# A change to a kernel

A Trainium2 kernel in Tile for eight cores. Each change is traced through the code before it is run; then its result is given, and at the end why.

## The inputs

From the reference program:

~~~python
kernel_name = 'mk_xattn_ffn_d1_seqx_r8_934b3d'
~~~

The reference program's inputs, by name, type and shape, before any split over the cores:

~~~text
x: bfloat16 [64, 64, 128]
ctx_1024: bfloat16 [64, 64, 128]
L0_xattn_Wq: bfloat16 [128, 128]
L0_xattn_bq: bfloat16 [128]
L0_xattn_Wk: bfloat16 [128, 128]
L0_xattn_bk: bfloat16 [128]
L0_xattn_Wv: bfloat16 [128, 128]
L0_xattn_bv: bfloat16 [128]
L0_xattn_Wo: bfloat16 [128, 128]
L0_xattn_bo: bfloat16 [128]
L0_ffn_shared_w1: bfloat16 [256, 128]
L0_ffn_shared_w2: bfloat16 [128, 256]
L0_ffn_expert_w1: bfloat16 [8, 256, 128]
L0_ffn_expert_w2: bfloat16 [8, 128, 256]
L0_ffn_router_w: bfloat16 [8, 128]
L0_ffn_ln_gamma: bfloat16 [128]
L0_ffn_ln_beta: bfloat16 [128]
~~~

## The kernel

This version passes the check below.

~~~python
from contextlib import ExitStack
import numpy as np
import concourse.bass as bass
import concourse.tile as tile
from concourse import mybir
from concourse.masks import make_identity
from concourse.libnrt import PhysicalAddress, get_dma_mask_from_physical, logical_to_physical_core_id
F32 = mybir.dt.float32
BF = mybir.dt.bfloat16
ACT = mybir.ActivationFunctionType
ALU = mybir.AluOpType
AX = mybir.AxisListType
GROUP = [list(range(8))]
ALL8 = ("core_a", "core_b", "hbm")
SCALE = float(8 ** -0.5)
def input_shard_spec():
    return {
        "x": (ALL8, None, None),
        "ctx_1024": (ALL8, None, None),
        "L0_ffn_expert_w1": (ALL8, None, None),
        "L0_ffn_expert_w2": (ALL8, None, None),
        "L0_ffn_shared_w1": (ALL8, None),
        "L0_ffn_shared_w2": (ALL8, None),
    }
def _consts():
    p = np.arange(128)
    mask4 = ((p[:, None] // 8) % 4 == np.arange(4)[None]).astype(np.float32)
    ramp = np.broadcast_to(8.0 - np.arange(8, dtype=np.float32), (128, 8))
    eps = np.broadcast_to(np.array([1e-5, -0.5, -0.5], np.float32), (128, 3))
    rcp = np.broadcast_to(np.array([1 / 128, 1 / 128, 1 / 256, 1 / 256], np.float32), (128, 4)).copy()
    rcp[:32, 3] = 1 / 128
    return np.concatenate([mask4, ramp, eps, rcp], axis=1).astype(np.float32)
def kernel(tc: tile.TileContext, ins: dict, outs: list) -> None:
    nc = tc.nc
    out = outs[0]
    table = nc.inline_tensor(_consts())
    ENG = mybir.EngineType
    with ExitStack() as es:
        cp = es.enter_context(tc.sbuf_pool(name="cp", bufs=1))
        def T(shape, dt, name):
            return cp.tile(shape, dt, name=name)
        xt = T([128, 4, 128], BF, "xt")
        ct = T([128, 4, 128], BF, "ct")
        con = T([128, 19], F32, "con")
        wqkvo = T([128, 4, 128], BF, "wqkvo")
        wn = T([128, 6, 128], BF, "wn")
        cols = T([128, 3], BF, "cols")
        bkf = T([128, 1], F32, "bkf")
        eps1 = T([128, 1], F32, "eps1")
        rows = T([1, 4, 128], BF, "rows")
        rw = T([8, 128], BF, "rw")
        ident = T([128, 128], BF, "ident")
        mask4 = con[:, 0:4]
        ramp = con[:, 4:12]
        mhalf = con[:, 13:15]
        rcp = con[:, 18:19]
        ones = T([1, 256], BF, "ones")
        idle = T([128, 256], BF, "idle")
        vst = T([128, 4, 16, 4, 9], BF, "vst")
        wT = T([128, 3, 128], BF, "wT")
        ctT = T([128, 512], BF, "ctT")
        kT = T([128, 512], BF, "kT")
        qT = T([128, 256], BF, "qT")
        qm = T([128, 4, 512], BF, "qm")
        vc = T([128, 4, 128], BF, "vc")
        woP = T([64, 2, 128], BF, "woP")
        rwT = T([128, 8], BF, "rwT")
        gb = T([128, 3], F32, "gb")
        gam, bet = gb[:, 1:2], gb[:, 2:3]
        st = T([128, 4, 6], F32, "st")
        mv = T([128, 4, 2], F32, "mv")
        rs = T([128, 4], F32, "rs")
        xn = T([128, 4, 128], BF, "xn")
        xnT = T([128, 512], BF, "xnT")
        x1 = T([128, 4, 128], F32, "x1")
        wq = T([128, 6, 128], BF, "wq")
        wmine = T([128, 576], BF, "wmine")
        wall = T([128, 8, 320], BF, "wall")
        wall2 = T([128, 8, 256], BF, "wall2")
        wox = T([128, 2, 8, 8], BF, "wox")
        land = T([128, 8, 2, 256], BF, "land")
        hT = T([128, 512], BF, "hT")
        idxb = T([128, 512], BF, "idxb")
        yo = T([128, 4, 128], BF, "yo")
        st2 = T([128, 4, 6], F32, "st2")
        mv2 = T([128, 4, 2], F32, "mv2")
        vv = T([128, 4], F32, "vv")
        rs2 = T([128, 4], F32, "rs2")
        hn = T([128, 4, 128], BF, "hn")
        lg = T([128, 4, 8], F32, "lg")
        th = T([128, 4, 8], F32, "th")
        tb = T([128, 4, 8], F32, "tb")
        gate = T([128, 4], F32, "gate")
        xs = T([128, 4, 128], F32, "xs")
        sm = T([128, 6], F32, "sm")
        sc = T([128, 4], F32, "sc")
        inv = T([128, 4], F32, "inv")
        wk = es.enter_context(tc.sbuf_pool(name="wk", bufs=2))
        fk = es.enter_context(tc.sbuf_pool(name="fk", bufs=6))
        pA = es.enter_context(tc.psum_pool(name="pA", bufs=4))
        cc = es.enter_context(tc.collective(replica_groups=GROUP, shared_outs=[wall[:], wall2[:], land[:]], sems=4))
        es.enter_context(tc.manual_schedule(engines={ENG.PE, ENG.Activation, ENG.DVE, ENG.Pool, ENG.SP}))
        def tok(ap):
            return ap[:, :, :].rearrange("b s d -> (b s) d").rearrange("(u p sp) d -> p u (sp d)", u=2, p=128)
        def pa(shape, dt, name):
            return pA.tile(shape, dt, name=name, tag="pa")
        nc.scalar.preload_act_table_set("natural_log_exp_and_others")
        make_identity(nc, ident[:])
        nc.vector.memset(idle[:], 0.0)
        nc.vector.memset(eps1[:], 1e-5)
        nc.vector.memset(wn[:, 2:4, :], 0.0)
        nc.sync.dma_start(out=xt[:].rearrange("p (u a) d -> p u (a d)", u=2), in_=tok(ins["x"]))
        nc.sync.dma_start(out=ct[:].rearrange("p (u a) d -> p u (a d)", u=2), in_=tok(ins["ctx_1024"]))
        nc.sync.dma_start(out=wqkvo[:, 0, :], in_=ins["L0_xattn_Wq"][:, :])
        nc.sync.dma_start(out=wqkvo[:, 1, :], in_=ins["L0_xattn_Wk"][:, :])
        nc.sync.dma_start(out=wqkvo[:, 2, :], in_=ins["L0_xattn_Wv"][:, :])
        nc.sync.dma_start(out=wn[:, 0:2, :], in_=ins["L0_ffn_expert_w1"][0].rearrange("(k p) d -> p k d", p=128))
        nc.sync.dma_start(out=wn[0:32, 2, :], in_=ins["L0_ffn_shared_w1"][:, :])
        nc.sync.dma_start(out=wn[32:48, 2:4, :].rearrange("p k f -> p (k f)"), in_=ins["L0_ffn_shared_w2"][:, :])
        nc.sync.dma_start(out=con[:], in_=table[:])
        nc.sync.dma_start(out=wn[:, 4:6, :].rearrange("p k f -> p (k f)"), in_=ins["L0_ffn_expert_w2"][0])
        nc.sync.dma_start(out=wqkvo[:, 3, :], in_=ins["L0_xattn_Wo"][:, :])
        def row(i, n):
            nc.gpsimd.dma_start(out=rows[:, i, :], in_=ins[n][:].rearrange("(o d) -> o d", o=1))
        def col(i, n):
            with nc.allow_non_contiguous_dma(reason="bias columns"):
                nc.gpsimd.dma_start(out=cols[:, i : i + 1], in_=ins[n][:].rearrange("(p o) -> p o", o=1))
        row(0, "L0_xattn_bq")
        col(0, "L0_xattn_bk")
        row(2, "L0_xattn_bv")
        row(3, "L0_xattn_bo")
        col(1, "L0_ffn_ln_gamma")
        col(2, "L0_ffn_ln_beta")
        nc.gpsimd.dma_start(out=rw[:], in_=ins["L0_ffn_router_w"][:, :])
        nc.vector.memset(ones[:], 1.0)
        nc.vector.memset(vst[:], 0.0)
        for b4 in range(4):
            nc.vector.memset(vst[32 * b4 : 32 * b4 + 32, :, :, b4, 8], 1.0)
        es2 = ExitStack()
        pSp = es2.enter_context(tc.psum_pool(name="pS", bufs=2))
        def spin(n):
            d = pSp.tile([128, 2, 512], F32, name="d", tag="s")
            for _ in range(n):
                nc.tensor.matmul(d[:, 0, 0:256], idle[:, 0:128], idle[:])
        def ln1_stats(u):
            for t in (2 * u, 2 * u + 1):
                nc.vector.bn_stats(st[:, t, :], xt[:, t, :])
            for t in (2 * u, 2 * u + 1):
                nc.vector.bn_aggr(mv[:, t, :], st[:, t, :])
        def ln1_rs(u):
            us = slice(2 * u, 2 * u + 2)
            nc.scalar.activation(rs[:, us], mv[:, us, 1], ACT.Ln, bias=eps1[:])
            nc.scalar.activation(rs[:, us], rs[:, us], ACT.Exp, scale=-0.5)
        def ln1_norm(u):
            for t in (2 * u, 2 * u + 1):
                nc.vector.tensor_scalar(xn[:, t, :], xt[:, t, :], mv[:, t, 0:1], rs[:, t : t + 1], ALU.subtract, ALU.mult)
        def xn_trans(u):
            cu = slice(256 * u, 256 * u + 256)
            xps = pa([128, 256], BF, "xps")
            for i in range(2):
                nc.tensor.transpose(xps[:, 128 * i : 128 * i + 128], xn[:, 2 * u + i, :], ident[:])
            nc.vector.tensor_copy(xnT[:, cu], xps[:])
        def q_mm(u, name):
            cu = slice(256 * u, 256 * u + 256)
            q = pa([128, 256], F32, name)
            nc.tensor.matmul(q[:], rows[:, 0, :], ones[:, 0:256], start=True, stop=False)
            nc.tensor.matmul(q[:], wT[:, 0, :], xnT[:, cu], start=False, stop=True)
            return q
        def scores(u, half):
            s = pSp.tile([128, 2, 2, 256], F32, name="s", tag="s")
            for sp in range(2):
                t = 2 * u + sp
                for r2 in range(2):
                    r = 2 * half + r2
                    for b4 in range(4):
                        rr = slice(32 * r, 32 * r + 32)
                        pr = slice(32 * b4, 32 * b4 + 32)
                        q4 = qm[rr, :, :].rearrange("p v (u a b s) -> p v u a b s", u=2, a=2, b=4)[:, :, u, :, b4, :]
                        nc.tensor.matmul(
                            s[pr, r2, sp, :].rearrange("p (v a s) -> p v a s", v=4, a=2),
                            kT[rr, 128 * t + 32 * b4 : 128 * t + 32 * b4 + 32],
                            q4,
                            tile_position=(32 * r, 32 * b4),
                        )
            pe = wk.tile([128, 8, 2, 64], BF, name="pe", tag="pe", bufs=4)
            nc.scalar.activation(
                pe[:].rearrange("p (r v) a q -> p r a v q", r=2),
                s[:].rearrange("p r a (v q) -> p r a v q", v=4),
                ACT.Exp,
                scale=SCALE,
            )
            return pe
        def av(u, half, pe, o_ps):
            for sp in range(2):
                for h8 in range(8):
                    hp, hr = divmod(8 * half + h8, 2)
                    nc.tensor.matmul(o_ps[64 * hr : 64 * hr + 64, hp, :, :], pe[:, h8, sp, :], vst[:, 2 * u + sp, 8 * half + h8, :, :], start=(half == 0 and sp == 0 and h8 < 2), stop=(half == 1 and sp == 1 and h8 >= 6), tile_position=(0, 64 * hr))
        def onorm(o_ps):
            rz = wk.tile([128, 8, 4], F32, name="rz")
            on = wk.tile([128, 4, 8, 8], BF, name="on")
            nc.vector.reciprocal(rz[:], o_ps[:, :, :, 8])
            nc.vector.tensor_tensor(on[:].rearrange("p b h d -> p h b d"), o_ps[:, :, :, 0:8], rz[:].unsqueeze(3).to_broadcast([128, 8, 4, 8]), ALU.mult)
            return on
        def otrans(on, eng):
            tps = pa([128, 4, 128], BF, "tps")
            for b4 in range(4):
                nc.tensor.transpose(tps[0:64, b4, :], on[:, b4, :, :].rearrange("p h d -> p (h d)"), ident[:])
            oT = wk.tile([64, 4, 128], BF, name="oT")
            if eng is nc.vector:
                eng.tensor_copy(oT[:], tps[0:64, :, :])
            else:
                eng.copy(oT[:], tps[0:64, :, :])
            return oT
        def warm(n, d):
            for _ in range(n):
                nc.tensor.matmul(d[:].rearrange("p a b -> p (a b)"), idle[:, 0:128], idle[:])
        def oproj(u, oT, ao):
            for sp in range(2):
                nc.tensor.matmul(ao[:, sp, :], ones[:, 0:128], rows[:, 3, :], start=(sp == 0), stop=False)
            for sp in range(2):
                for hr in range(2):
                    for b4 in range(4):
                        nc.tensor.matmul(ao[32 * b4 : 32 * b4 + 32, sp, :], oT[:, b4, 64 * hr + 32 * sp : 64 * hr + 32 * sp + 32], woP[:, hr, :], start=False, stop=(sp == 1 and hr == 1), tile_position=(0, 32 * b4))
            nc.vector.tensor_tensor(x1[:, 2 * u : 2 * u + 2, :], xt[:, 2 * u : 2 * u + 2, :], ao[:], ALU.add)
        BLK = ((0, 1), (1, 2), (2, 4), (4, 6))
        def sums(lo, hi):
            nc.vector.tensor_reduce(sm[:, lo:hi], wn[:, lo:hi, :], AX.X, ALU.add, apply_absolute_value=True)
        def fold(j):
            nc.vector.tensor_tensor(sm[:, j : j + 1], sm[:, j : j + 1], sm[:, j + 1 : j + 2], ALU.add)
        def scales(j, k, n, mul):
            nc.vector.tensor_scalar(sc[:, k : k + n], sm[:, j : j + n], mul, 1e-5, ALU.mult, ALU.max)
        def invs(lo, hi):
            nc.vector.reciprocal(inv[:, lo:hi], sc[:, lo:hi])
        def quant_a(ks):
            for k in ks:
                lo, hi = BLK[k]
                nc.vector.tensor_scalar(wq[:, lo:hi, :], wn[:, lo:hi, :], inv[:, k : k + 1], 192.0, ALU.mult, ALU.add)
        def quant_b(lo, hi):
            nc.vector.tensor_scalar(wq[:, lo:hi, :], wq[:, lo:hi, :], 193.0, 191.0, ALU.min, ALU.max)
        def quant_c(ks):
            for k in ks:
                lo, hi = BLK[k]
                nc.vector.tensor_scalar(wq[:, lo:hi, :], wq[:, lo:hi, :], 192.0, sc[:, k : k + 1], ALU.subtract, ALU.mult)
        spin(14)
        ln1_stats(0)
        ln1_rs(0)
        ln1_stats(1)
        cps = pa([128, 512], BF, "cps")
        for t in range(4):
            nc.tensor.transpose(cps[:, 128 * t : 128 * t + 128], ct[:, t, :], ident[:])
        nc.scalar.copy(ctT[:], cps[:])
        wps = pa([128, 3, 128], BF, "wps")
        for i in range(3):
            nc.tensor.transpose(wps[:, i, :], wqkvo[:, i, :], ident[:])
        qq = [pa([128, 256], F32, "qa"), pa([128, 256], F32, "qb")]
        for i in range(2):
            nc.tensor.matmul(qq[i][:], rows[:, 0, :], ones[:, 0:256], start=True, stop=False)
        ln1_rs(1)
        ln1_norm(0)
        nc.vector.tensor_copy(wT[:], wps[:])
        xn_trans(0)
        nc.vector.tensor_copy(bkf[:], cols[:, 0:1])
        kps = pSp.tile([128, 2, 512], F32, name="kps", tag="s")
        nc.tensor.matmul(kps[:, 0, :], wT[:, 1, :], ctT[:])
        nc.scalar.activation(kT[:], kps[:, 0, :], ACT.Identity, bias=bkf[:])
        for i in range(2):
            nc.tensor.matmul(qq[i][:], wT[:, 0, :], xnT[:, 0:256], start=False, stop=True)
        ln1_norm(1)
        nc.vector.tensor_scalar(qm[:, 0, 0:256], qq[0][:], mask4[:, 0:1], None, ALU.mult)
        nc.scalar.mul(qm[:, 1, 0:256], qq[1][:], mask4[:, 1:2])
        nc.vector.tensor_scalar(qm[:, 2, 0:256], qq[0][:], mask4[:, 2:3], None, ALU.mult)
        nc.scalar.mul(qm[:, 3, 0:256], qq[1][:], mask4[:, 3:4])
        vps = pa([128, 4, 128], F32, "vps")
        nc.tensor.matmul(vps[:], ones[:, 0:128], rows[:, 2, :].unsqueeze(1).to_broadcast([1, 4, 128]), start=True, stop=False)
        for t in range(4):
            nc.tensor.matmul(vps[:, t, :], ctT[:, 128 * t : 128 * t + 128], wT[:, 2, :], start=False, stop=(t == 3))
        nc.scalar.copy(vc[:], vps[:])
        nc.gpsimd.tensor_copy(wox[:], wqkvo[:, 3, :].rearrange("o (hp hr d) -> o hr hp d", hr=2, d=8))
        for u in range(2):
            for b4 in range(4):
                pr = slice(32 * b4, 32 * b4 + 32)
                nc.gpsimd.tensor_copy(vst[pr, 2 * u : 2 * u + 2, :, b4, 0:8], vc[pr, 2 * u : 2 * u + 2, :].rearrange("p t (h d) -> p t h d", d=8))
        xn_trans(1)
        pe0a = scores(0, 0)
        q1 = pa([128, 256], F32, "q1")
        nc.tensor.matmul(q1[:], rows[:, 0, :], ones[:, 0:256], start=True, stop=False)
        nc.tensor.matmul(q1[:], wT[:, 0, :], xnT[:, 256:512], start=False, stop=True)
        wops = pa([128, 2, 128], BF, "wops")
        for i in range(2):
            nc.tensor.transpose(wops[0:64, i, :], wox[:, i, :, :].rearrange("o h d -> o (h d)"), ident[:])
        pe0b = scores(0, 1)
        sums(0, 4)
        nc.vector.tensor_copy(qT[:], q1[:])
        def mask1(v):
            nc.vector.tensor_scalar(qm[:, v, 256:512], qT[:], mask4[:, v : v + 1], None, ALU.mult)
        fold(2)
        mask1(0)
        scales(0, 0, 2, 1.0 / 128)
        mask1(1)
        scales(2, 2, 1, rcp)
        mask1(2)
        invs(0, 3)
        mask1(3)
        nc.vector.tensor_copy(woP[:], wops[0:64, :, :])
        quant_a((0, 1, 2))
        quant_b(0, 4)
        sums(4, 6)
        o0 = pa([128, 8, 4, 9], F32, "o0")
        av(0, 0, pe0a, o0)
        pe1a = scores(1, 0)
        av(0, 1, pe0b, o0)
        pe1b = scores(1, 1)
        on0 = onorm(o0)
        ao0 = pa([128, 2, 128], F32, "ao")
        warm(4, ao0)
        quant_c((0, 1, 2))
        q_ps = pa([128, 320], BF, "q_ps")
        oT0 = otrans(on0, nc.vector)
        for i in range(2):
            nc.tensor.transpose(q_ps[:, 128 * i : 128 * i + 128], wq[:, i, :], ident[:])
        nc.tensor.transpose(q_ps[:, 256:304], wq[0:48, 2, :], ident[0:48, 0:48])
        nc.tensor.transpose(q_ps[:, 304:320], wq[32:48, 3, :], ident[32:48, 32:48])
        nc.vector.tensor_copy(wmine[:, 0:320], q_ps[:])
        inc_w = cc.remote_dma_broadcast_einops(wall[:, :, 0:320], wmine[:, 0:320], remote_sem=cc.sems[0], repeat="R p f -> S p R f")
        cc.wait_inc(cc.sems[0], inc_w, acquire=[wall[:, :, 0:320]])
        fold(4)
        scales(4, 3, 1, 1.0 / 256)
        invs(3, 4)
        quant_a((3,))
        quant_b(4, 6)
        quant_c((3,))
        oproj(0, oT0, ao0)
        r_ps = pa([128, 256], BF, "r_ps")
        for i in range(2):
            nc.tensor.transpose(r_ps[:, 128 * i : 128 * i + 128], wq[:, 4 + i, :], ident[:])
        nc.scalar.copy(wmine[:, 320:576], r_ps[:])
        inc_v = cc.remote_dma_broadcast_einops(wall2[:], wmine[:, 320:576], remote_sem=cc.sems[3], repeat="R p f -> S p R f")
        cc.wait_inc(cc.sems[3], inc_v, acquire=[wall2[:]])
        def ln2(u):
            us = slice(2 * u, 2 * u + 2)
            for t in (2 * u, 2 * u + 1):
                nc.vector.bn_stats(st2[:, t, :], x1[:, t, :])
            for t in (2 * u, 2 * u + 1):
                nc.vector.bn_aggr(mv2[:, t, :], st2[:, t, :])
            nc.vector.tensor_scalar(vv[:, us], mv2[:, us, 1], 1.0 + 1e-5, 1e-10, ALU.mult, ALU.add)
            if u == 0:
                nc.scalar.activation(rs2[:, us], vv[:, us], ACT.Ln)
                nc.scalar.activation(rs2[:, us], rs2[:, us], ACT.Exp, scale=-0.5)
            else:
                nc.gpsimd.tensor_tensor(rs2[:, us], vv[:, us], mhalf, ALU.pow)
        def hnorm(u):
            cu = slice(256 * u, 256 * u + 256)
            hps = pa([128, 256], BF, "hps")
            for i in range(2):
                t = 2 * u + i
                nc.vector.tensor_scalar(hn[:, t, :], x1[:, t, :], mv2[:, t, 0:1], rs2[:, t : t + 1], ALU.subtract, ALU.mult)
                nc.tensor.transpose(hps[:, 128 * i : 128 * i + 128], hn[:, t, :], ident[:])
            if u == 0:
                nc.vector.tensor_scalar(hT[:, cu], hps[:], gam, bet, ALU.mult, ALU.add)
            else:
                nc.scalar.activation(hT[:, cu], hps[:], ACT.Identity, bias=bet, scale=gam)
        m2s = {}
        def route_a(u):
            us = slice(2 * u, 2 * u + 2)
            cu = slice(256 * u, 256 * u + 256)
            lps = pa([128, 2, 8], F32, "lps")
            for i in range(2):
                nc.tensor.matmul(lps[:, i, :], hT[:, 256 * u + 128 * i : 256 * u + 128 * i + 128], rwT[:])
            mx = wk.tile([128, 2], F32, name="mx")
            eq = wk.tile([128, 2, 8], F32, name="eq")
            m2 = wk.tile([128, 2], BF, name="m2")
            nc.vector.tensor_reduce(mx[:], lps[:], AX.X, ALU.max)
            for i in range(2):
                nc.vector.scalar_tensor_tensor(eq[:, i, :], lps[:, i, :], mx[:, i : i + 1], ramp, ALU.is_ge, ALU.mult)
            nc.vector.tensor_reduce(m2[:], eq[:], AX.X, ALU.max)
            nc.vector.tensor_tensor(lg[:, us, :], lps[:], mx[:].unsqueeze(2).to_broadcast([128, 2, 8]), ALU.subtract)
            m2s[u] = m2
        def route_b(u):
            cu = slice(256 * u, 256 * u + 256)
            m2 = m2s[u]
            ips = pa([128, 256], F32, "ips")
            for i in range(2):
                nc.tensor.matmul(ips[:, 128 * i : 128 * i + 128], m2[:, i : i + 1].to_broadcast([128, 128]), ident[:])
            if u == 0:
                nc.vector.tensor_copy(idxb[:, cu], ips[:])
            else:
                nc.scalar.copy(idxb[:, cu], ips[:])
        def gates_a(u):
            us = slice(2 * u, 2 * u + 2)
            nc.scalar.activation(th[:, us, :], lg[:, us, :], ACT.Tanh, scale=0.5)
        def gates_b(u):
            us = slice(2 * u, 2 * u + 2)
            nc.vector.tensor_scalar(tb[:, us, :], th[:, us, :], -1.0, 1.0, ALU.mult, ALU.add)
            nc.vector.reciprocal(tb[:, us, :], tb[:, us, :])
            nc.vector.scalar_tensor_tensor(tb[:, us, :], th[:, us, :], 1.0, tb[:, us, :], ALU.add, ALU.mult)
            nc.vector.tensor_reduce(gate[:, us], tb[:, us, :], AX.X, ALU.add)
            nc.vector.reciprocal(gate[:, us], gate[:, us])
        es2.close()
        pZ = es.enter_context(tc.psum_pool(name="pZ", bufs=4))
        hms = {}
        hs = {}
        def maskh(u, e, eng=nc.vector):
            cu = slice(256 * u, 256 * u + 256)
            hm = fk.tile([128, 256], BF, name="hm")
            if eng is nc.vector:
                eng.scalar_tensor_tensor(hm[:], idxb[:, cu], float(8 - e), hT[:, cu], ALU.is_equal, ALU.mult)
            else:
                pick = fk.tile([128, 256], BF, name="pick")
                eng.tensor_scalar(pick[:], idxb[:, cu], float(8 - e), None, ALU.is_equal)
                eng.tensor_tensor(hm[:], pick[:], hT[:, cu], ALU.mult)
            hms[u, e] = hm
        def up(u, e):
            cu = slice(256 * u, 256 * u + 256)
            rhs = hms.pop((u, e))[:] if (u, e) in hms else hT[:, cu]
            z = pZ.tile([128, 2, 256], F32, name="z", tag="z")
            for k in range(2):
                if e < 0:
                    for r in range(4):
                        nc.tensor.matmul(z[32 * r : 32 * r + 32, k, :], wall[:, 4 * k + r, 256:288], rhs, tile_position=(0, 32 * r))
                else:
                    nc.tensor.matmul(z[:, k, :], wall[:, e, 128 * k : 128 * k + 128], rhs)
            h1 = fk.tile([128, 2, 256], BF, name="h1")
            nc.scalar.activation(h1[:], z[:], ACT.Silu)
            hs[u, e] = h1
        def postmask(u, e):
            cu = slice(256 * u, 256 * u + 256)
            h1 = hs[u, e]
            nc.vector.scalar_tensor_tensor(h1[:], idxb[:, cu].unsqueeze(1).to_broadcast([128, 2, 256]), float(8 - e), h1[:], ALU.is_equal, ALU.mult)
        def down(u, e, y):
            h1 = hs.pop((u, e))
            for k in range(2):
                w2 = wall[:, :, 288 + 16 * k : 304 + 16 * k] if e < 0 else wall2[:, e, 128 * k : 128 * k + 128]
                for i in range(2):
                    nc.tensor.matmul(y[:, i, :], h1[:, k, 128 * i : 128 * i + 128], w2, start=(e <= 0 and k == 0 and i == 0), stop=(e in (-1, 7) and k == 1 and i == 1))
        def ysum(u, y):
            us = slice(2 * u, 2 * u + 2)
            nc.vector.tensor_tensor(xs[:, us, :], x1[:, us, :], y[:], ALU.add)
        def yout(u, y):
            for i in range(2):
                t = 2 * u + i
                nc.vector.scalar_tensor_tensor(yo[:, t, :], y[:, i, :], gate[:, t : t + 1], xs[:, t, :], ALU.mult, ALU.add)
        ov = out[:, :, :].rearrange("b s d -> (b s) d").rearrange("(r u p sp) d -> p r u (sp d)", r=8, u=2, p=128)
        def send(u):
            src = yo[:, 2 * u : 2 * u + 2, :].rearrange("p a d -> p (a d)")
            for arm in tc.SwitchCoreId([ENG.Pool, ENG.SP], n=128):
                me = arm.logical % 8
                root_lg = arm.logical - me
                root = logical_to_physical_core_id(root_lg, arm.node_id_4, trn_type="TRN2")
                if me == 0:
                    cc.wait_entry_barrier(synchronizes=[land[:]])
                    total = 0
                    for r in range(1, 8):
                        pr = logical_to_physical_core_id(root_lg + r, arm.node_id_4, trn_type="TRN2")
                        total += bin(get_dma_mask_from_physical(pr, root)).count("1")
                    nc.sync.dma_start(out=ov[:, 0, u, :], in_=src)
                    cc.wait_inc(cc.sems[1 + u], total, acquire=[land[:, 1:8, u, :]])
                    nc.sync.dma_start(out=ov[:, 1:8, u, :], in_=land[:, 1:8, u, :])
                else:
                    pad = PhysicalAddress.from_phys(root, node_id=arm.node_id_4)
                    cc.remote_dma(
                        land[:, me, u, :],
                        src,
                        remote_sem=cc.sems[1 + u],
                        pid=pad.pnc,
                        routing_id=pad.rid,
                        dma_engine_mask=get_dma_mask_from_physical(arm.pa.phys, root),
                    )
        seq = [(u, e) for u in range(2) for e in range(-1, 8)]
        G = nc.gpsimd
        side = {
            0: [(maskh, 0, 3, G)],
            1: [(postmask, 0, 0)],
            2: [(maskh, 0, 4), (ln2, 1), (gates_a, 0)],
            3: [(maskh, 0, 5, G), (hnorm, 1)],
            4: [(maskh, 0, 6), (route_a, 1)],
            5: [(maskh, 0, 7, G), (route_b, 1)],
            6: [(gates_b, 0), (maskh, 1, 0)],
            7: [(maskh, 1, 1, G), (gates_a, 1)],
            8: [(maskh, 1, 2)],
            9: [(maskh, 1, 3, G), (gates_b, 1)],
            10: [(maskh, 1, 4)],
            11: [(maskh, 1, 5)],
            12: [(maskh, 1, 6, G)],
            13: [(maskh, 1, 7)],
        }
        ys = {}
        o1 = pa([128, 8, 4, 9], F32, "o1")
        av(1, 0, pe1a, o1)
        av(1, 1, pe1b, o1)
        rps = pa([128, 8], BF, "rps")
        nc.tensor.transpose(rps[:], rw[:], ident[0:8, 0:8])
        ao1 = pa([128, 2, 128], F32, "ao")
        warm(4, ao1)
        ln2(0)
        nc.vector.tensor_copy(rwT[:], rps[:])
        nc.vector.tensor_copy(gb[:], cols[:])
        nc.scalar.preload_act_table_set("silu_and_others")
        on1 = onorm(o1)
        hnorm(0)
        oT1 = otrans(on1, nc.scalar)
        route_a(0)
        up(*seq[0])
        up(*seq[1])
        route_b(0)
        maskh(0, 1)
        maskh(0, 2)
        oproj(1, oT1, ao1)
        for n, (u, e) in enumerate(seq):
            for f, *arg in side.get(n, []):
                f(*arg)
            if n + 2 < len(seq):
                up(*seq[n + 2])
            if e < 0:
                ys[u] = (pa([128, 2, 128], F32, "ysh"), pa([128, 2, 128], F32, "yrt"))
            down(u, e, ys[u][0 if e < 0 else 1])
            if e < 0:
                ysum(u, ys[u][0])
            if e == 7:
                yout(u, ys[u][1])
                send(u)
~~~

## The check

Each version is built for the chip and then run in the instruction-level simulator with its race detector on. The run must end, and the outputs must be finite and agree with the reference within bounds. A version can fail by a data race, a semaphore race, a deadlock, NaN or inf, wrong values, a read of memory that it has not written, or a refusal by the build. The simulator fills memory that was never written with NaN and refuses most reads of bytes that still belong to an earlier tile. Tile gives a tile its slot at its first write; tiles of one tag take their slots in the order in which the code first writes them, while other ready work may be reordered; a deadlock over slots is found when the kernel is built.

## Change 1, to the kernel above

~~~diff
--- before.py
+++ after.py
@@ -93,6 +93,11 @@
         gate = T([128, 4], F32, "gate")
         xs = T([128, 4, 128], F32, "xs")
         sm = T([128, 6], F32, "sm")
+        zr = T([128, 2, 32], F32, "zr")
+        bad = T([128, 64], BF, "bad")
+        onec = T([128, 1], BF, "onec")
+        flag = T([1, 1], F32, "flag")
+        junk = T([1, 64], F32, "junk")
         sc = T([128, 4], F32, "sc")
         inv = T([128, 4], F32, "inv")
         wk = es.enter_context(tc.sbuf_pool(name="wk", bufs=2))
@@ -131,6 +136,7 @@
         row(3, "L0_xattn_bo")
         col(1, "L0_ffn_ln_gamma")
         col(2, "L0_ffn_ln_beta")
+        nc.gpsimd.memset(onec[:], 1.0)
         nc.gpsimd.dma_start(out=rw[:], in_=ins["L0_ffn_router_w"][:, :])
         nc.vector.memset(ones[:], 1.0)
         nc.vector.memset(vst[:], 0.0)
@@ -195,17 +201,21 @@
                 for h8 in range(8):
                     hp, hr = divmod(8 * half + h8, 2)
                     nc.tensor.matmul(o_ps[64 * hr : 64 * hr + 64, hp, :, :], pe[:, h8, sp, :], vst[:, 2 * u + sp, 8 * half + h8, :, :], start=(half == 0 and sp == 0 and h8 < 2), stop=(half == 1 and sp == 1 and h8 >= 6), tile_position=(0, 64 * hr))
-        def onorm(o_ps):
+        def onorm(o_ps, u=None):
             rz = wk.tile([128, 8, 4], F32, name="rz")
             on = wk.tile([128, 4, 8, 8], BF, name="on")
             nc.vector.reciprocal(rz[:], o_ps[:, :, :, 8])
+            if u is not None:
+                zu = zr[:, u, :].rearrange("p (h b) -> p h b", b=4)
+                nc.scalar.copy(zu, o_ps[:, :, :, 8])
+                nc.gpsimd.tensor_tensor(zu, zu, rz[:], ALU.add)
             nc.vector.tensor_tensor(on[:].rearrange("p b h d -> p h b d"), o_ps[:, :, :, 0:8], rz[:].unsqueeze(3).to_broadcast([128, 8, 4, 8]), ALU.mult)
             return on
-        def otrans(on, eng):
+        def otrans(on, eng, oT=None):
             tps = pa([128, 4, 128], BF, "tps")
             for b4 in range(4):
                 nc.tensor.transpose(tps[0:64, b4, :], on[:, b4, :, :].rearrange("p h d -> p (h d)"), ident[:])
-            oT = wk.tile([64, 4, 128], BF, name="oT")
+            oT = wk.tile([64, 4, 128], BF, name="oT") if oT is None else oT
             if eng is nc.vector:
                 eng.tensor_copy(oT[:], tps[0:64, :, :])
             else:
@@ -310,7 +320,7 @@
         pe1a = scores(1, 0)
         av(0, 1, pe0b, o0)
         pe1b = scores(1, 1)
-        on0 = onorm(o0)
+        on0 = onorm(o0, 0)
         ao0 = pa([128, 2, 128], F32, "ao")
         warm(4, ao0)
         quant_c((0, 1, 2))
@@ -359,7 +369,7 @@
                 nc.vector.tensor_scalar(hT[:, cu], hps[:], gam, bet, ALU.mult, ALU.add)
             else:
                 nc.scalar.activation(hT[:, cu], hps[:], ACT.Identity, bias=bet, scale=gam)
-        m2s = {}
+        m2s = [T([128, 2], BF, f"m2_{u}") for u in range(2)]
         def route_a(u):
             us = slice(2 * u, 2 * u + 2)
             cu = slice(256 * u, 256 * u + 256)
@@ -368,13 +378,12 @@
                 nc.tensor.matmul(lps[:, i, :], hT[:, 256 * u + 128 * i : 256 * u + 128 * i + 128], rwT[:])
             mx = wk.tile([128, 2], F32, name="mx")
             eq = wk.tile([128, 2, 8], F32, name="eq")
-            m2 = wk.tile([128, 2], BF, name="m2")
+            m2 = m2s[u]
             nc.vector.tensor_reduce(mx[:], lps[:], AX.X, ALU.max)
             for i in range(2):
                 nc.vector.scalar_tensor_tensor(eq[:, i, :], lps[:, i, :], mx[:, i : i + 1], ramp, ALU.is_ge, ALU.mult)
             nc.vector.tensor_reduce(m2[:], eq[:], AX.X, ALU.max)
             nc.vector.tensor_tensor(lg[:, us, :], lps[:], mx[:].unsqueeze(2).to_broadcast([128, 2, 8]), ALU.subtract)
-            m2s[u] = m2
         def route_b(u):
             cu = slice(256 * u, 256 * u + 256)
             m2 = m2s[u]
@@ -465,6 +474,63 @@
                         routing_id=pad.rid,
                         dma_engine_mask=get_dma_mask_from_physical(arm.pa.phys, root),
                     )
+        def slow_exp(u, half):
+            pe = wk.tile([128, 8, 2, 64], BF, name="pe", tag="pe", bufs=4)
+            for r2 in range(2):
+                r = 2 * half + r2
+                rr = slice(32 * r, 32 * r + 32)
+                z = pZ.tile([128, 2, 256], F32, name="z", tag="z")
+                for sp in range(2):
+                    t = 2 * u + sp
+                    for b4 in range(4):
+                        q4 = qm[rr, :, :].rearrange("p v (u a b s) -> p v u a b s", u=2, a=2, b=4)[:, :, u, :, b4, :]
+                        nc.tensor.matmul(
+                            z[32 * b4 : 32 * b4 + 32, sp, :].rearrange("p (v a s) -> p v a s", v=4, a=2),
+                            kT[rr, 128 * t + 32 * b4 : 128 * t + 32 * b4 + 32],
+                            q4,
+                            tile_position=(32 * r, 32 * b4),
+                        )
+                ma = wk.tile([128, 256], F32, name="ma")
+                mb = wk.tile([128, 256], F32, name="mb")
+                mr = wk.tile([128, 8], F32, name="mr")
+                sd = wk.tile([128, 2, 256], F32, name="sd")
+                nc.vector.tensor_copy(mb[:], z[:, 0, :])
+                nc.vector.tensor_tensor(ma[:], z[:, 1, :], mb[:], ALU.max)
+                nc.vector.transpose(mb[:], ma[:])
+                nc.vector.tensor_reduce(mr[:], mb[:].rearrange("p (c k) -> p c k", k=32), AX.X, ALU.max)
+                nc.vector.tensor_copy(ma[:].rearrange("p (c k) -> p c k", k=32), mr[:].unsqueeze(2).to_broadcast([128, 8, 32]))
+                nc.vector.transpose(mb[:], ma[:])
+                nc.vector.tensor_tensor(sd[:], z[:], mb[:].unsqueeze(1).to_broadcast([128, 2, 256]), ALU.subtract)
+                nc.scalar.activation(
+                    pe[:, 4 * r2 : 4 * r2 + 4, :, :].rearrange("p v a q -> p a v q"),
+                    sd[:].rearrange("p a (v q) -> p a v q", v=4),
+                    ACT.Exp,
+                    scale=SCALE,
+                )
+            return pe
+        def guard(oT1):
+            fp = pa([1, 64], F32, "fp")
+            nc.tensor.matmul(fp[:], onec[:], bad[:])
+            nc.scalar.activation(junk[:], fp[:], ACT.Copy, accum_out=flag[:])
+            unsafe = nc.values_load(flag[:].bitcast(mybir.dt.int32), engines=(ENG.PE, ENG.Activation, ENG.DVE))
+            with tc.If(unsafe != 0, preferred_fallthrough_block=False):
+                nc.scalar.preload_act_table_set("natural_log_exp_and_others")
+                for u in range(2):
+                    pes = [slow_exp(u, half) for half in range(2)]
+                    o_ps = pa([128, 8, 4, 9], F32, "o_ps")
+                    for half in range(2):
+                        av(u, half, pes[half], o_ps)
+                    on = onorm(o_ps)
+                    if u == 0:
+                        oT = otrans(on, nc.vector)
+                        ao = pa([128, 2, 128], F32, "ao")
+                        oproj(0, oT, ao)
+                        ln2(0)
+                    else:
+                        otrans(on, nc.vector, oT1)
+                nc.scalar.preload_act_table_set("silu_and_others")
+                hnorm(0)
+                route_a(0)
         seq = [(u, e) for u in range(2) for e in range(-1, 8)]
         G = nc.gpsimd
         side = {
@@ -489,16 +555,18 @@
         av(1, 1, pe1b, o1)
         rps = pa([128, 8], BF, "rps")
         nc.tensor.transpose(rps[:], rw[:], ident[0:8, 0:8])
-        ao1 = pa([128, 2, 128], F32, "ao")
-        warm(4, ao1)
+        warm(4, pa([128, 2, 128], F32, "wm"))
         ln2(0)
         nc.vector.tensor_copy(rwT[:], rps[:])
         nc.vector.tensor_copy(gb[:], cols[:])
         nc.scalar.preload_act_table_set("silu_and_others")
-        on1 = onorm(o1)
+        on1 = onorm(o1, 1)
+        nc.gpsimd.tensor_scalar(bad[:], zr[:].rearrange("p u c -> p (u c)"), 1e25, None, ALU.is_lt)
         hnorm(0)
         oT1 = otrans(on1, nc.scalar)
         route_a(0)
+        guard(oT1)
+        ao1 = pa([128, 2, 128], F32, "ao")
         up(*seq[0])
         up(*seq[1])
         route_b(0)
~~~

### Trace

1. Hunks in order.
   - New `cp` tiles: `zr` [128,2,32] F32, `bad` [128,64] BF, `onec` [128,1] BF, `flag` [1,1] F32, `junk` [1,64] F32.
   - Pool memset of `onec`.
   - `onorm` gains `u`: a ScalarE copy of the denominators into `zr`, and a Pool add of `rz`.
   - `otrans` may take an existing `oT`.
   - `on0` calls `onorm(o0, 0)`.
   - `m2s` becomes two fixed tiles, and `route_a` writes `m2s[u]`.
   - New `slow_exp` (tags `pe`, `z`, `ma`, `mb`, `mr`, `sd`) and `guard` (`fp`, a register load, `tc.If`).
   - Tail: `warm` gets its own tile `wm`, Pool writes `bad`, `guard(oT1)` is called, and `ao1` is created afterwards.

2. Space. `zr` adds 256 B, `bad` 128 B, `junk` 256 B; `ma` and `mb` are 1 KiB each and `sd` 2 KiB, each twice, so about 9 KiB with `mr`. The largest existing tiles are `land` at 8192 B and `wall` at 5120 B. Nothing comes near 208 KiB.

3. `onorm` with `u`. `nc.vector.reciprocal(rz[:], o_ps[:, :, :, 8])` and `nc.scalar.copy(zu, o_ps[:, :, :, 8])` read one PSUM bank from two engines. Can they collide? The Trainium skill says even two reads in one bank and quadrant raise the error. Both go through the tile `o_ps`, and Tile serializes same-bank pairs of different engines within a tensor, so the copy is ordered against the reciprocal and the later multiply. Shapes: `zr[:, u, :]` with 32 columns becomes [128,8,4], equal to both sources. The Pool add touches only `zu` and `rz`, both SBUF, which suits an engine without PSUM access.

4. Flag arithmetic. `bad` is 1 where `zr < 1e25`. For ordinary inputs the denominator plus its reciprocal is small, so every entry is 1. `fp` = `onec`^T · `bad` gives 128 per column; the accumulator over 64 columns gives 8192.0, whose bits 0x46000000 are nonzero. So `unsafe != 0` holds and the branch is taken on ordinary data. The comparison looks inverted relative to the name, but both arms claim to produce the same result, so the slow arm has to be checked for values.

5. Writers before first reads. `onec`: Pool memset near the start. `zr[:,0]` from `on0`, `zr[:,1]` from `on1`, both before `bad`. `flag` is the accumulator output of the Copy. The matmul is K=128, M=1, N=64, BF on both sides, F32 out in one bank: legal.

6. Engines in the If. The register is loaded on PE, Activation and DVE. `slow_exp` uses tensor, vector, scalar. `onorm(o_ps)` has `u=None`, so no Pool. `ln2(0)` takes the `u == 0` arm, ScalarE Ln and Exp, not the Pool `pow`. `otrans` and `oproj` use PE and DVE; `hnorm(0)` and `route_a(0)` also PE and DVE. No instruction lands on an engine without the condition.

7. `slow_exp` by hand, u=0, half=0, r2=0: r=0, `rr` 0..31. `z` is [128,2,256] F32 = 2048 B, one bank. For sp=0, b4=0: keys `kT[0:32, 0:32]`, output partitions 0..31, 4·2·32=256 columns, tile (0,0). All eight matmuls of this bank use row tile 0. For r2=1, r=1, a fresh `z`. Middle trip u=0, half=1, r2=0: r=2, t=0,1. Last trip u=1, half=1, r2=1: r=3, t=3, b4=3 uses `kT[96:128, 480:512]`, in range. Does starting sp=1 spoil sp=0? A `first_mm` clears bits, not data, and no further accumulation into sp=0 follows. Different row tiles never share a live bank, and a reused `z` slot waits for the subtract that read it.

8. The max. `mb` = z[:,0], then `ma` = max with z[:,1]: one PSUM input per instruction. The 32×32 block transpose gives mb[32b+i, 32c+j] = ma[32b+j, 32c+i]. Reducing over 32 leaves in `mr[32b+i, c]` the maximum over both sp and all 32 keys for query column 32c+i. The copy spreads it along k and the second transpose puts it at mb[32b+k, 32c+i]. `sd = z - mb` subtracts one number per query across all its 64 keys, which cancels in `o/denominator`. The Trainium skill describes the 32×32 block transpose but gives no dtype rule for it, so that F32 use is a residual uncertainty.

9. Exp layout. `pe[:, 4*r2 : 4*r2+4]` permuted to (a,v,q) has 2·4·64, and `sd` as (a,v,q) matches. Index h8 = 4·r2+v is the one `av` consumes. `natural_log_exp_and_others` is loaded at the head of the If, covers Exp and the Ln in `ln2(0)`, and `silu_and_others` returns before leaving. Either arm thus exits with the silu set active.

10. Live data. `qm`, `kT`, `vst`, `woP`, `xt` are all written earlier and not overwritten since. `oproj(0, oT, ao)` recomputes `x1[:, 0:2]` from `xt`, so it replaces instead of adding twice. `ln2(0)`, `hnorm(0)`, `route_a(0)` replace `mv2`, `rs2`, `hT`, `lg`, `m2s[0]`. The readers `up`, `route_b(0)`, `gates_a(0)` come after `guard`. Half 1 needs only `oT1`, rewritten in place by `otrans(on, nc.vector, oT1)`, before `oproj(1, oT1, ao1)`.

11. Could slots deadlock? `pA` has four: after o1, rps, wm and hps, the tiles tps, lps, fp, slow o_ps and the next tps each need a slot that a finished tile has freed. o1, rps, wm, hps and the first tps all have their last access before the branch. `ao` and the u=1 o_ps then need one each. `ao1` no longer spans the branch, so nothing outside is held open in `pA`. `pe`: four buffers hold pe0a..pe1b; four slow ones replace them after their `av`. `oT`: oT0 in one, oT1 in the other; the slow `oT` takes oT0's after `oproj(0)`. `rz`, `on`, `mx`, `eq` rotate over finished users. No cycle appears.

12. `m2`: fixed tiles remove the rebinding across the branch; `route_b` reads `m2s[u]` whichever arm wrote last. `wm` is written and never read, like `d` in `spin`. Internals of `values_load` and its bounds handling are not printed.

13. Weighing. The riskiest access is the in-branch rewrite of `oT1`, `x1` and `m2s[0]`, closed by `guard(oT1)` preceding `up`, `route_b(0)` and `oproj(1, ...)`, with fixed or still-live tiles. The always-taken branch costs time but computes the same softmax. The remaining risk is a build rule for the branch or the F32 transpose. The forecast is a pass.

Verdict before the run: it passes the check (chance of passing: 72 in 100).

### Result

The version passed the check.

## Why change 1 passed

A near version deadlocked:

~~~text
concourse.bass_interp.DeadlockException: Deadlock detected!
Tile o_ps_656 (needed by I-568, BassTileConditionalBlock from kernel.py::517) is waiting for a slot of tag 'pa' of pool 'pA' (bufs=4); only 1 of that tag's slots is held (by ao_514), but this control-flow block can't start until as many are free as its body uses.
If the tiles on a line above must be live at the same time, raise bufs= for their tag or give some of them another tag.
Core 0, ins I-875, InstMatmult from kernel.py::429 deadlocked waiting for instruction I-862, InstTensorScalarPtr from kernel.py::369 to complete in instruction I-875
[cut]
~~~

From that version to this one:

~~~diff
--- before.py
+++ after.py
@@ -370,5 +370,5 @@
             else:
                 nc.scalar.activation(hT[:, cu], hps[:], ACT.Identity, bias=bet, scale=gam)
-        m2s = {}
+        m2s = [T([128, 2], BF, f"m2_{u}") for u in range(2)]
         def route_a(u):
             us = slice(2 * u, 2 * u + 2)
@@ -379,5 +379,5 @@
             mx = wk.tile([128, 2], F32, name="mx")
             eq = wk.tile([128, 2, 8], F32, name="eq")
-            m2 = wk.tile([128, 2], BF, name="m2")
+            m2 = m2s[u]
             nc.vector.tensor_reduce(mx[:], lps[:], AX.X, ALU.max)
             for i in range(2):
@@ -385,5 +385,4 @@
             nc.vector.tensor_reduce(m2[:], eq[:], AX.X, ALU.max)
             nc.vector.tensor_tensor(lg[:, us, :], lps[:], mx[:].unsqueeze(2).to_broadcast([128, 2, 8]), ALU.subtract)
-            m2s[u] = m2
         def route_b(u):
             cu = slice(256 * u, 256 * u + 256)
@@ -557,6 +556,5 @@
         rps = pa([128, 8], BF, "rps")
         nc.tensor.transpose(rps[:], rw[:], ident[0:8, 0:8])
-        ao1 = pa([128, 2, 128], F32, "ao")
-        warm(4, ao1)
+        warm(4, pa([128, 2, 128], F32, "wm"))
         ln2(0)
         nc.vector.tensor_copy(rwT[:], rps[:])
@@ -564,9 +562,10 @@
         nc.scalar.preload_act_table_set("silu_and_others")
         on1 = onorm(o1, 1)
-        nc.gpsimd.tensor_scalar(bad[:], zr[:].rearrange("p u c -> p (u c)"), 1e25, None, ALU.is_gt)
+        nc.gpsimd.tensor_scalar(bad[:], zr[:].rearrange("p u c -> p (u c)"), 1e25, None, ALU.is_lt)
         hnorm(0)
         oT1 = otrans(on1, nc.scalar)
         route_a(0)
         guard(oT1)
+        ao1 = pa([128, 2, 128], F32, "ao")
         up(*seq[0])
         up(*seq[1])
~~~

The place that could most easily break is the slot demand of the conditional. The body of `with tc.If(unsafe != 0, ...)` takes `pa` tiles repeatedly (`o_ps`, `tps`, `ao`, again `o_ps` and `tps`, then `hps`, `lps`): seven tiles through `bufs=4`.

The message states the rule: the control-flow block "can't start until as many are free as its body uses". It is not enough that slots come free one by one inside.

The near version wrote `ao1` with `warm(4, ao1)` before `guard(oT1)`. Its last use is `oproj(1, oT1, ao1)`, after the guard. So one slot, "held (by ao_514)", stayed held until work that follows the block. At most three of four could be free, so the block could not start. The stuck matmul I-875 waits for I-862, likely the `hT` write of `hnorm(0)` inside the block.

Here `warm(4, pa([128, 2, 128], F32, "wm"))` uses a tile with no later use, and `ao1 = pa([128, 2, 128], F32, "ao")` stands after `guard(oT1)`. The other earlier tiles (`o1`, `rps`, `hps`, `tps`, `lps`, `fp`) are last used before the block. All four slots can therefore be freed.

With `ALU.is_lt`, ordinary denominators give a nonzero flag, so the run should have exercised the block's values.

On a chip. No chip run of this version is shown, and a pass in the simulator leaves that open.

The trace in hindsight. Step 11 decided it: "`ao1` no longer spans the branch, so nothing outside is held open in `pA`". It followed slots tile by tile and did not have the rule that the whole block waits for its slots; its fact still satisfies that rule.

Step 2's "about 9 KiB with `mr`" holds as the sum of all the tiles it lists: two buffers of 1 + 1 + 2 KiB make 8192 B, `mr` adds 2 × 32 B, and `zr`, `bad` and `junk` add 640 B, 8896 B before padding. Nothing turned on it.

The pass settles, for build and simulator, the doubt of step 8 over the F32 transpose and that of step 12 over `values_load`, whose internals are not printed. Step 4's reading, that the branch is taken on ordinary data, follows from the code.

To carry over. When a conditional block is added in Tile, list for each pool tag the tiles written before it, not used in its body and still used after it: by the message, the block starts only when as many slots are free as its body uses, so a body that uses all four leaves no room for such a tile held across it.
